# A change to a kernel

A Trainium2 kernel in raw Bass. Each change is traced through the code before it is run; then its result is given, and at the end why.

## The inputs

From the reference program:

~~~python
kernel_name = 'mk_xattn_ffn_d1_seqx_r4_190d19'
~~~

The reference program's inputs, by name, type and shape:

~~~text
x: float32 [16, 256, 256]
ctx_1024: float32 [16, 256, 256]
L0_xattn_Wq: float32 [256, 16, 64]
L0_xattn_bq: float32 [16, 64]
L0_xattn_Wk: float32 [256, 16, 64]
L0_xattn_bk: float32 [16, 64]
L0_xattn_Wv: float32 [256, 16, 64]
L0_xattn_bv: float32 [16, 64]
L0_xattn_Wo: float32 [16, 64, 256]
L0_xattn_bo: float32 [256]
L0_ffn_wq: float32 [256, 256]
L0_ffn_bq: float32 [256]
L0_ffn_wk: float32 [256, 256]
L0_ffn_bk: float32 [256]
L0_ffn_wv: float32 [256, 256]
L0_ffn_bv: float32 [256]
L0_ffn_wo: float32 [256, 256]
L0_ffn_bo: float32 [256]
L0_ffn_ln1_g: float32 [256]
L0_ffn_ln1_b: float32 [256]
L0_ffn_ln2_g: float32 [256]
L0_ffn_ln2_b: float32 [256]
L0_ffn_wr: float32 [256, 8]
L0_ffn_w1: float32 [8, 256, 1024]
L0_ffn_b1: float32 [8, 1024]
L0_ffn_w2: float32 [8, 1024, 256]
L0_ffn_b2: float32 [8, 256]
~~~

## The kernel

This version passes the check below. Parts that the changes do not touch are left out, as marked.

~~~python
from contextlib import ExitStack
import concourse.bass as bass
from concourse import mybir
F32 = mybir.dt.float32
F32R = mybir.dt.float32r
BF16 = mybir.dt.bfloat16
I32 = mybir.dt.int32
U32 = mybir.dt.uint32
ALU = mybir.AluOpType
ACT = mybir.ActivationFunctionType
AX_X = mybir.AxisListType.X
P = 128
# ... lines 13 to 15 left out
def xattn_moe(nc, x, ctx, Wq, bq, Wk, bk, Wv, bv, Wo, bo, swq, sbq, swk, sbk, swv, sbv, swo, sbo,
              g1, b1n, g2, b2n, wr, w1, b1, w2, b2, out):
    B, S, D = x.shape
    _, H, HD = Wq.shape
    E, _, F = w1.shape
    T = B * S
    C = -(-T // 4)
    KD, TT = D // P, S // P
    HT = H * HD // P
    SD = D // H
    GX, GY = H // 2, H // 4
# ... lines 27 to 29 left out
    assert S == 256 and D == 256 and HD == 64 and SD == 16 and H == 16 and E == 8 and C == 1024
    SPARE = 256
    n2_d = nc.dram_tensor("n2_rows", (T, D), F32).ap()
    gates_d = nc.dram_tensor("gate_rows", (T * 2, 1), F32).ap()
    route_d = nc.dram_tensor("route_rows", (B, P, TT * 16), F32).ap()
    qk_d = [nc.dram_tensor(f"self_{n}_rows", (H, 3, SD, S), F32).ap() for n in "qk"]
    slot_d = [nc.dram_tensor(f"slot_tokens_{j}", (E * C, 1), I32).ap() for j in range(2)]
    whole = ExitStack()
    with whole:
        def sem(name):
            return whole.enter_context(nc.semaphore(name))
# ... lines 41 to 46 left out
        Op = [psum(f"attn_out{k}") for k in range(2)]
        Dn = [psum(f"dense{k}") for k in range(2)]
# ... lines 49 to 53 left out
        g2c, b2c = keep("g2c", [P, KD]), keep("b2c", [P, KD])
        part_a = ExitStack()
        def sa(name, shape, dt=F32):
            return part_a.enter_context(nc.sbuf_tensor(name, shape, dt))
# ... lines 58 to 64 stand in the diff
        QT, KT = sa("QT", [P, HT, S]), sa("KT", [P, HT, S])
        Vx = sa("Vx", [P, TT, H, HD])
# ... lines 67 to 73 stand in the diff
        SQ, SK = sa("self_q", [P, HT, S], F32R), sa("self_k", [P, HT, S], F32R)
        Vs = sa("Vs", [P, TT, H, 2 * SD])
# ... lines 76 to 84 stand in the diff
        bqc, bkc = sa("bqc", [P, HT]), sa("bkc", [P, HT])
        columns = sa("columns", [P, 4, KD])
        sbqc, sbkc, g1c, b1c = (columns[:, k, :] for k in range(4))
        wrs = sa("wrs", [P, KD, E])
        nm = sa("neg_max", [P, TT, H])
        nmy = sa("self_neg_max", [P, TT, H])
        bvc, sbvc = nmy[:, 0, 0:HT], nmy[:, 0, HT:HT + KD]
        my = sa("shift_rows", [P, S])
        spare_ids, no_ids = (OY[:, k, 0:E * C // P].bitcast(I32) for k in range(2))
        by_tile = sa("by_tile", [P, 4, TT])
        neghalf, tok_f, rs_zn, rs_xn = (by_tile[:, k, :] for k in range(4))
        den, rcx, rcy = sa("den", [P, 2, 4]), sa("rcx", [P, 2, 4]), sa("rcy", [P, TT * 4])
        st = sa("ln_st", [P, TT, 6])
        zs, xs = ((st, sa(f"mv_{n}", [P, TT, 2]), rs) for n, rs in (("z_n1", rs_zn), ("x_n2", rs_xn)))
        stats = {"z": zs, "n1": zs, "x": xs, "n2": xs}
        R = sa("route", [P, TT, 16])
        mr = sa("masked_ranks", [P, TT, 2, E])
        eq, m1 = mr[:, 0, :, :], mr[:, 1, :, :]
        L2 = sa("L2", [P, TT, E])
        M = sa("masks", [P, TT, 2, E], BF16)
        slot, oob = L2[:, :, 0:2], L2[:, :, 2:4]
        slot_u = sa("slot_u", [P, TT, 2], U32)
        tok_i = sa("tok_i", [P, TT], I32)
# ... lines 108 to 111 left out
        w1s, w2s = sc("w1s", [P, KD, F]), sc("w2s", [P, FT, D])
        W1 = [(sc(f"W1h{k}", [P, KD, F], F32R), sc(f"W1l{k}", [P, KD, F], F32R)) for k in range(2)]
        W2 = [(sc(f"W2h{k}", [P, FT, D], F32R), sc(f"W2l{k}", [P, FT, D], F32R)) for k in range(2)]
        b1e = [sc(f"b1e{k}", [P, FT]) for k in range(2)]
        b2e = [sc(f"b2e{k}", [P, D]) for k in range(2)]
        Xg = [sc(f"Xg{k}", [P, 2, D]) for k in range(4)]
        XTf = sc("XTf", [P, KD, 256])
        XT = [(sc(f"XTh{k}", [P, KD, 256], F32R), sc(f"XTl{k}", [P, KD, 256], F32R)) for k in range(2)]
        hid = [sc(f"hid{k}", [P, 2, 256]) for k in range(2)]
        HT_ = [(sc(f"Hh{k}", [P, FT, 256], F32R), sc(f"Hl{k}", [P, FT, 256], F32R)) for k in range(2)]
        ys = [sc(f"ys{k}", [P, 2, D]) for k in range(2)]
# ... lines 123 to 139 left out
        ld_qkb, ld_small, ld_x, ld_c, ld_r = sem("ld_qkb"), sem("ld_small"), sem("ld_x"), sem("ld_c"), sem("ld_r")
# ... lines 141 to 146 left out
        mv_done = {n: sem(f"mv_{n}") for n in ("x", "z", "n1", "n2")}
        rs_done = {n: sem(f"rs_{n}") for n in ("x", "z", "n1", "n2")}
        rs_link = {n: sem(f"rs_link_{n}") for n in ("x", "z", "n1", "n2")}
        bn_link = {n: sem(f"bn_link_{n}") for n in ("x", "z", "n1", "n2")}
        ln_done = {n: sem(f"ln_{n}") for n in ("x", "z", "n1", "n2")}
        dense_full, dense_hi, dense_free = ([sem(f"dense{k}_{n}") for k in range(2)] for n in ("full", "hi", "free"))
        scoresT_full, scoresT_free = ([sem(f"scoresT{k}_{n}") for k in range(2)] for n in ("full", "exp"))
        scores_full, scores_free = ([sem(f"scores{k}_{n}") for k in range(2)] for n in ("full", "free"))
        negy_full, moved = sem("negy_full"), sem("moved")
        x_max_done, p_norm = sem("x_max_done"), sem("p_norm")
# ... lines 157 to 163 stand in the diff
        qk_stored = [[sem(f"stored_{n}{t}") for t in range(KD)] for n in "qk"]
        qk_placed = [[sem(f"placed_{n}{c}") for c in range(4)] for n in "qk"]
        shift_placed = sem("shift_placed")
        ld_self = sem("ld_self")
# ... lines 168 to 170 left out
        def split(src, w):
            return [(src, w[0], w[1])]
        def wide(buf):
            return buf.rearrange("p (k n) -> p k n", k=KD)
# ... lines 175 to 190 left out
        def first(b, n=1):
            return isinstance(b, int) and b < n
# ... lines 193 to 213 left out
        def has(b):
            return not isinstance(b, int) or 0 <= b < B
# ... lines 216 to 229 left out
        DENSE = [("P3bT", -3), ("v01", 0), ("v11", 0), ("logits", -3), ("T0", 1), ("T1", 1), ("q0", 1), ("P2T", -1),
# ... lines 231 to 234 left out
        dbank = {job: n % 2 for n, (job, _) in enumerate(DENSE)}
# ... lines 236 to 245 left out
        def dense(job):
            return Dn[dbank[job]]
        def is_full(job, i):
            return dense_full[dbank[job]], D_USE[dbank[job]].upto(job, i)
        def has_hi(job, i):
            return dense_hi[dbank[job]], D_HI[dbank[job]].upto(job, i)
        def is_free(job, i):
            return dense_free[dbank[job]], D_USE[dbank[job]].upto(job, i)
# ... lines 254 to 258 left out
        def wait_dense(pe, job, i):
            wait_before(pe, dense_free[dbank[job]], D_USE[dbank[job]].upto(job, i))
# ... lines 261 to 263 left out
        def bank(ps, n=2):
            return ps[:, :].rearrange("p (a c) -> p a c", a=n)
        ROWS = (slice(0, 64), slice(64, 128))
        def three(pe, outp, lhs, rhs, a, b, start, stop):
            pe.matmul(outp, a(lhs[0]), b(rhs[0]), start=start, stop=False)
            pe.matmul(outp, a(lhs[1]), b(rhs[0]), start=False, stop=False)
            return pe.matmul(outp, a(lhs[0]), b(rhs[1]), start=False, stop=stop)
        def project_3(pe, job, lhs, rhs):
            for j in range(2):
                for k in range(KD):
                    last = three(pe, bank(dense(job))[:, j, :], lhs, rhs, lambda m: m[:, k, j * P:(j + 1) * P],
                                 lambda m: m[:, k, :], k == 0, k == KD - 1)
            last.then_inc(dense_full[dbank[job]], 1)
        def project_f32(pe, job, lhs, rhs):
            for j in range(2):
                for k in range(KD):
                    last = pe.matmul(bank(dense(job))[:, j, :], lhs[:, k, j * P:(j + 1) * P], rhs[:, k, :],
                                     start=k == 0, stop=k == KD - 1)
            last.then_inc(dense_full[dbank[job]], 1)
        def pe_transpose_in(pe, src, dst):
            for t in range(TT):
                for k in range(KD):
                    last = pe.transpose(bank(dst)[:, k, t * P:(t + 1) * P], src[:, t, k * P:(k + 1) * P], ident[:, :])
            return last
        def pe_project(pe, job, w, act_t, t0):
            for j in range(2):
                for k in range(KD):
                    last = three(pe, bank(dense(job))[:, j, :], w, act_t,
                                 lambda m, k=k, j=j: m[:, k, (t0 + j) * P:(t0 + j + 1) * P],
                                 lambda m, k=k: m[:, k, :], k == 0, k == KD - 1)
            last.then_inc(dense_full[dbank[job]], 1)
        def pe_T(pe, i, n):
            b, job = i + 1, f"T{n}"
            if not has(b):
                return
            wait_dense(pe, job, i)
            if n == 0:
# ... lines 301 to 307 stand in the diff
                return
            wait_dense(pe, job, i)
            if n == 0:
                pe.wait_ge(*is_free("T0" if kind == "q" else "T1", i))
                if first(b):
                    pe.wait_ge(w_lo, 1 if kind == "q" else 2)
            pe_project(pe, job, *((Wqs, zT) if kind == "q" else (Wks, cT)), 2 * n)
        def pe_v(pe, i, n, half):
# ... lines 316 to 319 left out
            if first(b):
                pe.wait_ge(w_lo, 3)
            for k in range(KD):
                last = three(pe, dense(job)[:, :], cT, Wvs, lambda m: m[:, k, n * P:(n + 1) * P],
                             lambda m: m[:, k, half * 512:(half + 1) * 512], k == 0, k == KD - 1)
            last.then_inc(dense_full[dbank[job]], 1)
        def x1_batch(i, t):
            return i + 1 if t < 2 else i
        def pe_X1(pe, i, t):
# ... lines 329 to 336 left out
            for q in range(TT):
                at = slice(q * P, (q + 1) * P)
                for s, rows in enumerate(ROWS):
                    last = pe.matmul(bank(Sn[s])[:, q, :], QT[rows, t, at], KT[rows, t, :], start=True, stop=True)
# ... lines 341 to 344 left out
        def pe_Y1(pe, i, t):
# ... lines 346 to 353 left out
            for q in range(TT):
                for s in range(2):
                    rows = slice(64 * s, 64 * s + 3 * SD)
                    last = pe.matmul(bank(Sn[s])[:, q, :], SQ[rows, t, q * P:(q + 1) * P], SK[rows, t, :],
# ... lines 358 to 369 left out
        def pe_XT(pe, i, p):
            if not has(i):
                return
            pe.wait_ge(p_norm, i * GX + p + 1)
# ... lines 374 to 381 left out
        def pe_Y2(pe, i, u):
# ... lines 383 to 390 left out
            for j in range(2):
                for s in range(2):
                    rows = slice(64 * s, 64 * s + 3 * SD + 1)
                    last = pe.matmul(bank(Sp[s])[:, j, :], SK[rows, 2 * g + j, k * P:(k + 1) * P],
# ... lines 395 to 397 left out
        def pe_XAV(pe, i, p):
# ... lines 399 to 404 left out
            if p == GX // 2:
                for job in ("v01", "v11"):
                    pe.wait_ge(*is_free(job, i))
            wait_some(pe, ot_ready, b * GX + p)
            for s in range(2):
                pe.wait_ge(scoresT_free[s], ST_USE.upto(f"X{p}", i))
            for k in range(TT):
                for s, rows in enumerate(ROWS):
                    last = pe.matmul(Op[0][rows, 0:S], Vx[:, k, 2 * p + s, :], PT[:, s, k * S:(k + 1) * S],
# ... lines 414 to 416 left out
        def pe_YAV(pe, i, u):
# ... lines 418 to 427 left out
            for j in range(4):
                pe.matmul(Op[1][32 * j:32 * j + 32, 0:S], Vs[:, k, 4 * g + j, :],
                          PT[:, 2 + 2 * (u % 2) + j % 2, j // 2 * S:(j // 2 + 1) * S], start=k == 0, stop=k == TT - 1)\
                    .then_inc(y2_av, 1)
        def pe_YT(pe, i, g):
# ... lines 433 to 437 left out
            for q in range(TT):
                last = pe.transpose(dense(job)[:, q * P:(q + 1) * P], OY[:, g % 2, q * P:(q + 1) * P], ident[:, :])
            last.then_inc(dense_full[dbank[job]], 1)
        def pe_XO(pe, i, q, half):
            if not has(i):
                return
            if q == 0 and half == 0:
# ... lines 445 to 456 stand in the diff
            if not has(i - 1):
# ... lines 458 to 464 stand in the diff
            wait_dense(pe, job, i)
            if job == "P2q":
                pe.wait_ge(norm_halves, i)
                if first(i - 1):
# ... lines 469 to 473 left out
        def pe_P3aT(pe, i):
# ... lines 475 to 478 left out
            pe_transpose_in(pe, O2, dense("P3aT")).then_inc(dense_full[dbank["P3aT"]], 1)
        def pe_P3am(pe, i):
# ... lines 481 to 484 left out
            project_f32(pe, "P3am", O2T, swos)
        def pe_P3bT(pe, i):
# ... lines 487 to 489 left out
            pe.wait_ge(ln_done["n2"], i - 2)
            pe_transpose_in(pe, n2, dense("P3bT")).then_inc(dense_full[dbank["P3bT"]], 1)
        def pe_logits(pe, i):
# ... lines 493 to 496 left out
            for t in range(TT):
                for k in range(KD):
                    last = pe.matmul(dense("logits")[:, t * E:(t + 1) * E], tf[:, k, t * P:(t + 1) * P], wrs[:, k, :],
                                     start=k == 0, stop=k == KD - 1)
            last.then_inc(dense_full[dbank["logits"]], 1)
        def pe_ranks(pe, i):
# ... lines 503 to 509 left out
            o = dense("ranks")
# ... lines 511 to 513 left out
            pe.matmul(o[:, 16:32], ones_b[:, :], mm[0], start=False, stop=False)
            last = pe.matmul(o[:, 16:32], ones_b[:, :], macc[:, :], start=False, stop=True)
            last.then_inc(dense_full[dbank["ranks"]], 1)
        def pe_biases(pe):
# ... lines 518 to 524 stand in the diff
                                 start=t == 0, stop=t == KD - 1)
            last.then_inc(bias_full, 1)
        cnt_full, idsT_full = sem("cnt_full"), sem("idsT_full")
# ... lines 528 to 546 left out
        TB, MB, YB = Sp[0], [Sp[1], Sn[0], Sn[1], Op[0]], [Op[1], Dn[0]]
# ... lines 548 to 552 left out
        def c_T(pe, j, k):
# ... lines 554 to 556 left out
            if not (first(j) and k == 0):
                pe.wait_ge(xtf_ready, g)
            for q in range(2):
                for d in range(KD):
                    last = pe.transpose(bank(TB)[:, d, q * P:(q + 1) * P], Xg[r][:, q, d * P:(d + 1) * P], ident[:, :])
            last.then_inc(cx_full, 1)
        def c_M1(pe, j, k):
# ... lines 564 to 567 left out
            for c in range(4):
                if not (first(j) and k == 0):
                    pe.wait_ge(relu_done, g * 4 + c - 3)
                for i2 in range(2):
                    f = 2 * c + i2
                    for d in range(KD):
                        last = three(pe, bank(MB[c])[:, i2, :], W1[e2], XT[k % 2], lambda m: m[:, d, f * P:(f + 1) * P],
                                     lambda m: m[:, d, :], d == 0, d == KD - 1)
# ... lines 576 to 706 left out
        def _(act):
            def split_hi(tensors):
                for n in tensors:
                    act.wait_ge(ld_w[n], 16)
                    for src, h, _ in weight_parts[n][1]:
                        last = act.activation(h, src, ACT.Copy, scale=XS if n == 0 else 1.0)
                    last.then_inc(w_hi, 1)
            def T(i, n):
# ... lines 715 to 717 left out
                act.wait_ge(*is_full(job, i))
                act.activation((zT, cT)[n][0], bank(dense(job)), ACT.Copy).then_inc(dense_hi[dbank[job]], 1)
            def q(i, n):
# ... lines 721 to 723 left out
                act.wait_ge(*is_full(job, i))
                for j in range(2):
                    last = act.activation(QT[:, 2 * n + j, :], bank(dense(job))[:, j, :], ACT.Identity,
                                          bias=bqc[:, 2 * n + j:2 * n + j + 1])
                last.then_inc(dense_free[dbank[job]], 1)
            def v(i, n, half):
# ... lines 730 to 732 left out
                act.wait_ge(*is_full(job, i))
                act.activation(Vx[:, n, half * 8:half * 8 + 8, :],
                               dense(job)[:, :].rearrange("p (h c) -> p h c", c=HD), ACT.Copy)\
                   .then_inc(dense_free[dbank[job]], 1)
            def neg_y(i, half):
# ... lines 738 to 741 left out
                act.activation(my[0:H // 2, :].bitcast(F32R), Sn[0][0:H // 2, 0:S], ACT.Copy).then_inc(scores_free[0], 1)
            def x_exp(i, t):
# ... lines 744 to 747 left out
                for s in range(2):
# ... lines 749 to 754 left out
                    for q in range(TT):
                        last = act.activation(PN[:, r, s, q, :], bank(Sn[s])[:, q, :], ACT.Exp, bias=nm[:, q, h:h + 1],
                                              accum_out=den[:, r, 2 * s + q:2 * s + q + 1])
                    last.then_inc(scores_free[s], 1)
            def xt_out(i, p):
# ... lines 760 to 762 left out
                wait_some(act, x2_av, (i * GX + p) * 2)
                act.activation(PT[:, 0, :], Sp[0][:, :], ACT.Copy).then_inc(scoresT_free[0], 1)
            def ot(i, p):
# ... lines 766 to 772 stand in the diff
                    return
                for s in range(2):
                    act.wait_ge(scoresT_full[s], ST_USE.upto(f"Y{u}", i))
                    wait_some(act, y2_av, b * 32 + 4 * (u - 1))
                    act.activation(PT[:, 2 + 2 * (u % 2) + s, :], Sp[s][:, :], ACT.Exp, scale=YS).then_inc(scoresT_free[s], 1)
            def affine(job, g, c):
                for k in range(KD):
                    last = act.activation(tf[:, k, :], bank(dense(job))[:, k, :], ACT.Identity, scale=g[:, k:k + 1],
                                          bias=c[:, k:k + 1])
                return last
            def P3bT(i):
                if not has(i - 3):
                    return
                act.wait_ge(*is_full("P3bT", i))
                affine("P3bT", g2c, b2c).then_inc(dense_free[dbank["P3bT"]], 1)
            def P2T(i):
                if not has(i - 1):
                    return
                act.wait_ge(*is_full("P2T", i))
                affine("P2T", g1c, b1c).then_inc(dense_free[dbank["P2T"]], 1)
            def P2(i, job):
                if not has(i - 1):
                    return
                act.wait_ge(*is_full(job, i))
                if job == "P2v":
                    act.activation(Vs[:, :, :, 0:SD], dense(job)[:, :].rearrange("p (t h r) -> p t h r", t=TT, r=SD),
                                   ACT.Copy).then_inc(dense_free[dbank[job]], 1)
                    return
                parts, bias = (q_parts, sbqc) if job == "P2q" else (k_parts, sbkc)
                if has(i - 2):
                    for t in range(KD):
                        act.wait_ge(qk_stored[job == "P2k"][t], (i - 1) * 48)
                for j in range(2):
                    last = act.activation(parts[0][:, j, :], bank(dense(job))[:, j, :], ACT.Identity,
                                          bias=bias[:, j:j + 1])
                last.then_inc(dense_hi[dbank[job]], 1)
            def P3aT(i):
                if not has(i - 2):
                    return
                act.wait_ge(*is_full("P3aT", i))
                act.activation(O2T[:, :, :], bank(dense("P3aT")), ACT.Copy).then_inc(dense_free[dbank["P3aT"]], 1)
# ... lines 814 to 827 left out
            def body(i):
# ... lines 829 to 878 left out
                if first(i):
                    act.wait_ge(ld_self, 80)
# ... lines 881 to 884 left out
            def weights(e, e2):
# ... lines 886 to 888 left out
                act.activation(W1[e2][0][:, :, :], w1s[:, :, :], ACT.Copy).then_inc(we_hi, 1)
# ... lines 890 to 892 left out
                act.activation(W2[e2][0][:, :, :], w2s[:, :, :], ACT.Copy).then_inc(we_hi, 1)
# ... lines 894 to 902 left out
            def relu(j, k):
# ... lines 904 to 906 left out
                for c in range(5):
# ... lines 908 to 915 left out
                    if c:
                        act.wait_ge(relu_done, g * 4 + c)
                        if c == 1 and not (first(j) and k < 2):
                            act.wait_ge(m2_full, g - 1)
                        act.activation(HT_[k % 2][0][:, 2 * c - 2:2 * c, :], hid[(c - 1) % 2][:, :, :],
                                       ACT.Copy).then_inc(h_hi, 1)
# ... lines 922 to 937 left out
        def _(dve):
            def f32(ap):
                return ap.bitcast(F32)
            def split_lo(tensors):
                for n in tensors:
                    dve.wait_ge(w_hi, n + 1)
                    for src, h, low in weight_parts[n][1]:
                        if n == 0:
                            last = dve.scalar_tensor_tensor(low, src, XS, f32(h), ALU.mult, ALU.subtract)
                        else:
                            last = dve.tensor_tensor(low, src, f32(h), ALU.subtract)
                    last.then_inc(w_lo, 1)
            def ln_stats(n, src, b):
                st, mv, _ = stats[n]
                for t in range(TT):
                    last = dve.bn_stats(st[:, t, :], src[:, t, :])
# ... lines 954 to 958 left out
            def ln_apply(n, src, dst, b):
                _, mv, rs = stats[n]
                dve.wait_ge(rs_done[n], b + 1)
                for t in range(TT):
                    last = dve.tensor_scalar(dst[:, t, :], src[:, t, :], mv[:, t, 0:1], rs[:, t:t + 1],
                                             ALU.subtract, ALU.mult)
                last.then_inc(ln_done[n], 1)
            def lnx_stats(b):
                if not has(b):
                    return
                dve.wait_ge(ld_x, b * 16 + 16)
# ... lines 970 to 976 stand in the diff
                dve.wait_ge(*is_free("XOm", b))
                ln_stats("z", xb, b)
            def lnz_apply(b):
# ... lines 980 to 982 left out
                ln_apply("z", xb, z, b)
            def ln1_stats(b):
                if not has(b):
                    return
                dve.wait_ge(ln_done["z"], b + 1)
# ... lines 988 to 994 stand in the diff
                dve.wait_ge(*is_free("P3am", b + 2))
                ln_stats("n2", zk, b)
            def ln2_apply(b):
# ... lines 998 to 1000 left out
                ln_apply("n2", zk, n2, b)
            def T_lo(i, n):
# ... lines 1003 to 1007 left out
                dve.tensor_tensor(m[1], bank(dense(job)), f32(m[0]), ALU.subtract)\
                   .then_inc(dense_free[dbank[job]], 1)
            def k(i, n):
# ... lines 1011 to 1013 left out
                dve.wait_ge(*is_full(job, i))
                for t in (2 * n, 2 * n + 1):
                    last = dve.tensor_scalar(KT[:, t, :], bank(dense(job))[:, t % 2, :], bkc[:, t:t + 1], None, ALU.add)
                last.then_inc(dense_free[dbank[job]], 1)
            def x_max(i, t):
                if not has(x1_batch(i, t)):
                    return
                for s in range(2):
                    dve.wait_ge(scores_full[s], S_MAX.upto(f"X{t}", i))
                    dve.tensor_reduce(nm[:, :, 2 * t + s], bank(Sn[s]), AX_X, ALU.max, negate=True)\
                       .then_inc(x_max_done, 1)
            def y_max(i, t):
                if not has(y1_batch(i, t)):
                    return
                for s in range(2):
                    dve.wait_ge(scores_full[s], S_MAX.upto(f"Y{t}", i))
                    dve.tensor_reduce(nmy[:, :, HT * (t // 4) + 4 * s + t % 4], bank(Sn[s]), AX_X, ALU.max,
# ... lines 1031 to 1037 left out
            def xt_out(i, p, heads=(1,)):
                if not has(i):
                    return
                for s in heads:
# ... lines 1042 to 1047 stand in the diff
                    return
                dve.wait_ge(y2_av, b * 32 + 8 * g + 8)
                if first(b) and g == 0:
                    for a in zeroed:
                        dve.wait_ge(a, 16)
                if has(b - 1) or g > 1:
                    before = (f"YT{g - 2}", i) if g > 1 else (f"YT{g + 2}", i - 1)
                    dve.wait_ge(*is_full(*before))
                dve.tensor_copy(OY[:, g % 2, :], Op[1][:, 0:S]).then_inc(oy_out, 1)
            def ynorm(i, g):
# ... lines 1058 to 1060 left out
                dve.wait_ge(*is_full(job, i))
                o = bank(dense(job))[:, 0, :].rearrange("p (q a c) -> p q a c", q=TT, a=4)
                r = rcy[:, :].rearrange("p (q a) -> p q a", q=TT)
                if not first(i, 3) or g:
# ... lines 1065 to 1068 left out
                dve.tensor_tensor(O2[:, :, g * 4 * SD:(g + 1) * 4 * SD].rearrange("p q (a c) -> p q a c", a=4),
                                  o[:, :, :, 0:SD], r.unsqueeze(3).to_broadcast([P, TT, 4, SD]),
                                  ALU.mult).then_inc(dense_free[dbank[job]], 1)
            def XO_add(i):
# ... lines 1073 to 1075 left out
                dve.wait_ge(*is_full("XOm", i))
                dve.tensor_tensor(xb[:, :, :], bank(dense("XOm")), xb[:, :, :], ALU.add)\
                   .then_inc(dense_free[dbank["XOm"]], 1)
            def norm_split(i):
                if not has(i - 1):
                    return
                dve.wait_ge(*is_free("P2T", i))
                dve.tensor_copy(nT[0][:, :, :], tf[:, :, :]).then_inc(norm_hi, 1)
                dve.wait_ge(norm_hi, i)
                dve.tensor_tensor(nT[1][:, :, :], tf[:, :, :], f32(nT[0][:, :, :]), ALU.subtract)\
                   .then_inc(norm_halves, 1)
            def P2_lo(i, job):
# ... lines 1088 to 1091 left out
                for j in range(2):
                    last = dve.scalar_tensor_tensor(parts[1][:, j, :], bank(dense(job))[:, j, :],
                                                    bias[:, j:j + 1], f32(parts[0][:, j, :]),
                                                    ALU.add, ALU.subtract)
                last.then_inc(dense_free[dbank[job]], 1)
            def z1_add(i):
# ... lines 1098 to 1100 left out
                dve.wait_ge(*is_full("P3am", i))
                dve.tensor_tensor(zk[:, :, :], bank(dense("P3am")), zk[:, :, :], ALU.add)\
                   .then_inc(dense_free[dbank["P3am"]], 1)
# ... lines 1104 to 1107 left out
            def router(b, part):
# ... lines 1109 to 1112 left out
                if part == 0:
                    dve.wait_ge(*is_full("logits", b + 3))
                    if not first(b):
                        dve.wait_ge(st_r, b * 16)
                    dve.tensor_copy(R[:, :, 0:E], dense("logits")[:, 0:TT * E].rearrange("p (t e) -> p t e", e=E))\
                       .then_inc(dense_free[dbank["logits"]], 1)
# ... lines 1119 to 1135 left out
            def ranks(b, part):
# ... lines 1137 to 1139 left out
                if part == 0:
                    dve.wait_ge(*is_full("ranks", b + 3))
                    dve.wait_ge(masks_ready, b + 1)
                    dve.tensor_tensor(mr[:, :, :, :], dense("ranks")[:, 0:32].rearrange("p (t a e) -> p t a e", t=TT, a=2),
                                      M[:, :, :, :], ALU.mult).then_inc(dense_free[dbank["ranks"]], 1)
# ... lines 1145 to 1150 left out
                elif part == 1:
                    link(dve.tensor_scalar(slot[:, :, :], R[:, :, 10:12], -float(C), float(E * C), ALU.mult, ALU.add))
                    link(dve.tensor_tensor(slot[:, :, 0], slot[:, :, 0], R[:, :, 8], ALU.add))
                    link(dve.scalar_tensor_tensor(slot[:, :, 1], slot[:, :, 1], float(C - 1), R[:, :, 9],
                                                  ALU.add, ALU.subtract))
                else:
                    link(dve.tensor_scalar(oob[:, :, :], R[:, :, 8:10], float(C), FAR, ALU.is_ge, ALU.mult))
                    link(dve.tensor_tensor(slot[:, :, :], slot[:, :, :], oob[:, :, :], ALU.add))
                    if not first(b):
                        dve.wait_ge(scattered, b * 64)
                    link(dve.tensor_copy(tok_i[:, :], tok_f[:, :]))
                    link(dve.tensor_scalar(tok_f[:, :], tok_f[:, :], float(S), None, ALU.add))
# ... lines 1163 to 1188 left out
            def body(i):
# ... lines 1190 to 1192 left out
                if first(i):
                    dve.wait_ge(bias_full, 1)
                    dve.tensor_tensor(bo_r[:, :], Op[1][:, 0:D], bo_r[:, :], ALU.add)
                    dve.tensor_tensor(sbo_r[:, :], Op[1][:, D:2 * D], sbo_r[:, :], ALU.add).then_inc(bias_ready, 1)
# ... lines 1197 to 1202 stand in the diff
                T_lo(i, 0)
                T_lo(i, 1)
# ... lines 1205 to 1210 stand in the diff
                norm_split(i)
                k(i, 0)
# ... lines 1213 to 1218 stand in the diff
                xt_out(i, 3)
                ynorm(i, 0)
                P2_lo(i, "P2k")
# ... lines 1222 to 1227 stand in the diff
                ynorm(i, 1)
# ... lines 1229 to 1234 stand in the diff
                ranks(i - 3, 0)
                x_max(i, 7)
# ... lines 1237 to 1242 stand in the diff
                ynorm(i, 2)
                x_max(i, 0)
# ... lines 1245 to 1256 stand in the diff
                y_max(i, 4)
                ln2_apply(i - 2)
                XO_add(i)
                if first(i):
                    dve.wait_ge(sw_hi, 1)
                    for src, (h, low) in sw_parts:
                        last = dve.tensor_tensor(low[:, :, :], src[:, :, :].bitcast(F32), f32(h[:, :, :]), ALU.subtract)
# ... lines 1264 to 1277 left out
            link(dve.tensor_tensor(tabf[:, 0, :], tabf[:, 0, :], tabf[:, 1, :], ALU.subtract))
# ... lines 1279 to 1289 left out
            def gates():
# ... lines 1291 to 1293 left out
                dve.tensor_tensor(ex[:, :, :], Rv[:, :, 0:E], over(v1, NT), ALU.subtract).then_inc(exb_in, 1)
                dve.tensor_tensor(bb[2][:, :], v2, v1, ALU.subtract).then_inc(exb_in, 1)
# ... lines 1296 to 1313 left out
            def weights(e, e2):
                dve.wait_ge(we_hi, e * 2 + 1)
                dve.tensor_tensor(W1[e2][1][:, :, :], w1s[:, :, :], f32(W1[e2][0][:, :, :]),
                                  ALU.subtract).then_inc(we_lo, 1)
                dve.wait_ge(we_hi, e * 2 + 2)
                dve.tensor_tensor(W2[e2][1][:, :, :], w2s[:, :, :], f32(W2[e2][0][:, :, :]),
                                  ALU.subtract).then_inc(we_lo, 1)
            def xt_split(j, k):
# ... lines 1322 to 1327 left out
                dve.tensor_tensor(XT[r][1][:, :, :], XTf[:, :, :], f32(XT[r][0][:, :, :]),
                                  ALU.subtract).then_inc(xt_ready, 1)
            def hid_lo(j, k):
                g = j * 8 + k
                for c in range(4):
                    dve.wait_ge(h_hi, g * 4 + c + 1)
                    o = slice(2 * c, 2 * c + 2)
                    dve.tensor_tensor(HT_[k % 2][1][:, o, :], hid[c % 2][:, :, :], f32(HT_[k % 2][0][:, o, :]),
                                      ALU.subtract).then_inc(h_ready, 1)
# ... lines 1337 to 1365 left out
        def _(pool):
# ... lines 1367 to 1414 left out
            def xb_bias(b):
# ... lines 1416 to 1420 left out
                pool.tensor_tensor(xb[:, :, :], xb[:, :, :], both(bo_r), ALU.add).then_inc(xb_ready, 1)
# ... lines 1422 to 1427 left out
            def keep_copies(b):
# ... lines 1429 to 1433 left out
                pool.tensor_copy(xh[:, :, :], xb[:, :, :]).then_inc(xk_ready, 1)
# ... lines 1435 to 1496 left out
            def add_y(j, k):
                g, r = j * 8 + k, k % 2
                hold(pool, y_ready, g + 1)
                if not (first(j) and k == 0):
# ... lines 1501 to 1510 left out
            def body_c(j):
                for k in range(8):
# ... lines 1513 to 1519 left out
                    elif not first(j):
# ... lines 1521 to 1526 left out
        def _(sp):
            def small(dst, src):
                sp.dma_start(dst, src, allow_slow_non_contiguous=True).then_inc(ld_small, 16)
# ... lines 1530 to 1534 left out
            def tokens(a, b):
                return rows(a.rearrange("(b s) d -> b s d", s=S), b)
            def load_x(b):
                sp.dma_start(xt[:, :, :], rows(x, b)).then_inc(ld_x, 16)
            def load_c(b):
                sp.dma_start(ct[:, :, :], rows(ctx, b)).then_inc(ld_c, 16)
            def load_r(b):
                sp.dma_start(xb[:, :, :], rows(x, b)).then_inc(ld_r, 16)
            load_x(0)
            load_c(0)
            def load_weights(tensors):
                for n in tensors:
                    (dst, src), _ = weight_parts[n]
                    sp.dma_start(dst, src).then_inc(ld_w[n], 16)
            load_weights(range(3))
# ... lines 1550 to 1556 stand in the diff
            small(sbo_r[:, :], sbo.partition_broadcast(P))
            for src, dst in ((sbq, sbqc), (sbk, sbkc), (sbv, sbvc)):
                small(dst[:, :], src.rearrange("(t p) -> p t", p=P))
            for src, dst in ((g1, g1c), (b1n, b1c), (g2, g2c), (b2n, b2c)):
# ... lines 1561 to 1567 stand in the diff
            sp.wait_ge(spare_ready, 1)
            for a, ids in enumerate((no_ids, spare_ids)):
                sp.dma_start(slot_d[a].rearrange("(p c) a -> p (c a)", p=P), ids).then_inc(zeroed[a], 16)
            sp.dma_start(out[T:T + SPARE, :].rearrange("(t p) d -> p t d", p=P), O2[:, :, :]).then_inc(spare_zeroed, 16)
# ... lines 1572 to 1578 left out
            def move_held(i):
# ... lines 1580 to 1582 left out
                if has(b - 1):
                    hold(sp, st_base, b * 16)
                    hold(sp, ln_done["n2"], b)
# ... lines 1586 to 1589 left out
            def store_qk(i, n):
# ... lines 1591 to 1594 left out
                for t in range(KD):
                    for k in range(3):
                        sp.dma_start(qk_d[n].rearrange("(t h) b r q -> t b h r q", t=KD)[t, k],
                                     pt[order[k]][:, t, :].bitcast(F32)).then_inc(qk_stored[n][t], 16)
            def place_qk(i, c):
# ... lines 1600 to 1606 left out
                for n, dst in enumerate((SQ, SK)):
                    sp.wait_ge(qk_stored[n][c // 2], b * 48 + 48)
                    for s in range(2):
                        sp.dma_start(dst[64 * s:64 * s + 3 * SD, at, :].bitcast(F32),
                                     qk_d[n].rearrange("(t s) b r q -> s (b r) t q", s=2)[s][:, at, :])\
                            .then_inc(qk_placed[n][c], 16)
            def body(i):
                move_held(i)
# ... lines 1615 to 1620 stand in the diff
                place_qk(i, 0)
                place_qk(i, 1)
                if has(i):
# ... lines 1624 to 1632 stand in the diff
                    sp.dma_start(route_d[i - 3] if isinstance(i, int) else
                                 route_d[bass.ds(i - 3, 1), :, :].rearrange("a p c -> (a p) c"),
                                 R[:, :, :].rearrange("p t c -> p (t c)")).then_inc(st_r, 16)
                place_qk(i, 3)
                place_shifts(i, 0)
                if has(i - 2):
                    sp.wait_ge(ln_done["n2"], i - 1)
# ... lines 1640 to 1656 left out
            def load_expert(e, e2):
                if not first(e):
                    sp.wait_ge(we_lo, e * 2 - 1)
                sp.dma_start(w1s[:, :, :], at(w1, e, "a (k p) f -> p (a k) f")).then_inc(ld_w1, 16)
                if not first(e):
                    sp.wait_ge(we_lo, e * 2)
                sp.dma_start(w2s[:, :, :], at(w2, e, "a (f p) d -> p (a f) d")).then_inc(ld_w2, 16)
                if not first(e, 2):
# ... lines 1665 to 1702 left out
~~~

## The check

Each version is built for the chip and then run in the instruction-level simulator with its race detector on. The run must end, and the outputs must be finite and agree with the reference within bounds. A version can fail by a data race, a semaphore race, a deadlock, NaN or inf, wrong values, a read of memory that it has not written, or a refusal by the build. The simulator fills memory that was never written with NaN and refuses most reads of bytes that still belong to an earlier tile.

## Change 1, to the kernel above

~~~diff
--- before.py
+++ after.py
@@ -58,7 +58,7 @@
         def pair(name, shape):
             return sa(name + "_hi", shape, F32R), sa(name + "_lo", shape, F32R)
         Wqs, Wks, Wvs = (pair(n, [P, KD, H * HD]) for n in ("Wq", "Wk", "Wv"))
-        Wos = sa("Wo", [P, HT, D])
+        Wos = pair("Wo", [P, HT, D])
         swos = sa("swo", [P, KD, D])
         swqs, swks, swvs = (pair(n, [P, KD, D]) for n in ("swq", "swk", "swv"))
         nT = pair("norm_T", [P, KD, S])
@@ -67,7 +67,7 @@
         ZC = sa("inputs_T", [P, 8, S], F32R)
         zT = ZC[:, 0:2, :], ZC[:, 2:4, :]
         cT = ZC[:, 4:6, :], ZC[:, 6:8, :]
-        OT = sa("OT", [P, HT, S])
+        OT = pair("OT", [P, HT, S])
         q_parts, k_parts = pair("q_parts", [P, KD, S]), pair("k_parts", [P, KD, S])
         PN = sa("P_rows", [P, 2, 2, TT, S])
         PT = sa("PT", [P, 6, TT * S])
@@ -76,9 +76,11 @@
         OY = sa("self_out_T", [P, 2, S])
         O2 = sa("O2", [P, TT, D])
         tf = sa("affine_T", [P, KD, S])
-        O2T = sa("O2T", [P, KD, S])
-        xt, ct, tn, xb = (sa(n, [P, TT, D]) for n in ("xt", "ct", "tn", "xb"))
+        O2T = tf
+        xt, ct, xb = (sa(n, [P, TT, D]) for n in ("xt", "ct", "xb"))
+        n1 = O2
         four = sa("rows", [P, 4 * TT, D])
+        Wo_f = four[:, :, :]
         z, zk, xk, n2 = (four[:, TT * k:TT * k + TT, :] for k in range(4))
         zh, xh = sa("z_held", [P, TT, D]), sa("x_held", [P, TT, D])
         bo_r, sbo_r = sa("bo_r", [P, D]), sa("sbo_r", [P, D])
@@ -157,7 +159,8 @@
         x2_av, y2_av = sem("x2_av"), sem("y2_av")
         rec_x, rec_y = sem("rec_x"), sem("rec_y")
         oy_out = sem("oy_out")
-        ot_ready = sem("ot_ready")
+        ot_hi, ot_ready = sem("ot_hi"), sem("ot_ready")
+        wo_hi, wo_lo = sem("wo_hi"), sem("wo_lo")
         bq_scaled = sem("bq_scaled")
         xb_ready, zk_ready, xk_ready, base_ready = sem("xb_ready"), sem("zk_ready"), sem("xk_ready"), sem("base_ready")
         st_base, st_n2, st_r = sem("st_base"), sem("st_n2"), sem("st_r")
@@ -301,7 +304,7 @@
                 pe.wait_ge(ln_done["x"], b + 1)
             else:
                 pe.wait_ge(ld_c, (b + 1) * 16)
-            pe_transpose_in(pe, (tn, ct)[n], dense(job)).then_inc(dense_full[dbank[job]], 1)
+            pe_transpose_in(pe, (xt, ct)[n], dense(job)).then_inc(dense_full[dbank[job]], 1)
         def pe_qk(pe, i, kind, n):
             b, job = i + 1, f"{kind}{n}"
             if not has(b):
@@ -445,12 +448,12 @@
                 wait_dense(pe, "XOm", i)
                 pe.wait_ge(ot_ready, i * GX + GX // 2)
                 if first(i):
-                    pe.wait_ge(ld_self, 80)
+                    pe.wait_ge(wo_lo, 1)
             if q == 0 and half == 1:
                 pe.wait_ge(ot_ready, i * GX + GX)
             for t in range(half * HT // 2, (half + 1) * HT // 2):
-                last = pe.matmul(bank(dense("XOm"))[:, q, :], OT[:, t, q * P:(q + 1) * P], Wos[:, t, :],
-                                 start=t == 0, stop=t == HT - 1)
+                last = three(pe, bank(dense("XOm"))[:, q, :], OT, Wos, lambda m: m[:, t, q * P:(q + 1) * P],
+                             lambda m: m[:, t, :], t == 0, t == HT - 1)
             if q == TT - 1 and half == 1:
                 last.then_inc(dense_full[dbank["XOm"]], 1)
         def pe_P2T(pe, i):
@@ -458,7 +461,7 @@
                 return
             wait_dense(pe, "P2T", i)
             pe.wait_ge(ln_done["n1"], i)
-            pe_transpose_in(pe, tn, dense("P2T")).then_inc(dense_full[dbank["P2T"]], 1)
+            pe_transpose_in(pe, n1, dense("P2T")).then_inc(dense_full[dbank["P2T"]], 1)
         def pe_P2(pe, i, job):
             if not has(i - 1):
                 return
@@ -518,7 +521,7 @@
             pe.wait_ge(ld_small, 16 * SMALL)
             pe.wait_ge(ld_self, 80)
             for t in range(HT):
-                pe.matmul(Op[1][:, 0:D], bvc[:, t:t + 1].to_broadcast([P, P]), Wos[:, t, :],
+                pe.matmul(Op[1][:, 0:D], bvc[:, t:t + 1].to_broadcast([P, P]), Wo_f[:, t, :],
                           start=t == 0, stop=t == HT - 1)
             for t in range(KD):
                 last = pe.matmul(Op[1][:, D:2 * D], sbvc[:, t:t + 1].to_broadcast([P, P]), swos[:, t, :],
@@ -766,7 +769,11 @@
                 if not has(i):
                     return
                 act.wait_ge(x2_av, (i * GX + p) * 2 + 2)
-                act.activation(OT[:, p, :], Op[0][:, 0:S], ACT.Copy).then_inc(ot_ready, 1)
+                if first(i) and p == 0:
+                    act.wait_ge(ld_self, 80)
+                    act.activation(Wos[0][:, :, :], Wo_f, ACT.Copy).then_inc(wo_hi, 1)
+                    act.wait_ge(wo_lo, 1)
+                act.activation(OT[0][:, p, :], Op[0][:, 0:S], ACT.Copy).then_inc(ot_hi, 1)
             def y_exp(i, u):
                 b = i - 2
                 if not has(b):
@@ -970,7 +977,7 @@
                 ln_stats("x", xt, b)
             def lnx_apply(b):
                 if has(b):
-                    ln_apply("x", xt, tn, b)
+                    ln_apply("x", xt, xt, b)
             def lnz_stats(b):
                 if not has(b):
                     return
@@ -988,7 +995,7 @@
                 ln_stats("n1", z, b)
             def ln1_apply(b):
                 if has(b):
-                    ln_apply("n1", z, tn, b)
+                    ln_apply("n1", z, n1, b)
             def ln2_stats(b):
                 if not has(b):
                     return
@@ -1042,6 +1049,14 @@
                     dve.wait_ge(scoresT_full[s], ST_USE.upto(f"X{p}", i))
                     wait_some(dve, x2_av, (i * GX + p) * 2)
                     dve.tensor_copy(PT[:, s, :], Sp[s][:, :]).then_inc(scoresT_free[s], 1)
+            def ot_lo(i, p):
+                if not has(i):
+                    return
+                if first(i) and p == 0:
+                    dve.wait_ge(wo_hi, 1)
+                    dve.tensor_tensor(Wos[1][:, :, :], Wo_f, f32(Wos[0][:, :, :]), ALU.subtract).then_inc(wo_lo, 1)
+                dve.wait_ge(ot_hi, i * GX + p + 1)
+                dve.tensor_tensor(OT[1][:, p, :], Op[0][:, 0:S], f32(OT[0][:, p, :]), ALU.subtract).then_inc(ot_ready, 1)
             def y_out_T(i, g):
                 b = i - 2
                 if not has(b):
@@ -1197,6 +1212,7 @@
                 lnz_apply(i - 1)
                 router(i - 3, 0)
                 x_rec(i, 2)
+                ot_lo(i, 0)
                 ln1_stats(i - 1)
                 y_max(i, 5)
                 xt_out(i, 1)
@@ -1205,6 +1221,7 @@
                 x_max(i, 3)
                 ln1_apply(i - 1)
                 x_rec(i, 3)
+                ot_lo(i, 1)
                 y_out_T(i, 0)
                 y_max(i, 6)
                 xt_out(i, 2)
@@ -1213,6 +1230,7 @@
                 x_max(i, 4)
                 router(i - 3, 1)
                 x_rec(i, 4)
+                ot_lo(i, 2)
                 P2_lo(i, "P2q")
                 y_max(i, 7)
                 router(i - 3, 2)
@@ -1222,6 +1240,7 @@
                 x_max(i, 5)
                 router(i - 3, 3)
                 x_rec(i, 5)
+                ot_lo(i, 3)
                 y_out_T(i, 1)
                 lnx_stats(i + 2)
                 xt_out(i, 4)
@@ -1229,6 +1248,7 @@
                 x_max(i, 6)
                 lnx_apply(i + 2)
                 x_rec(i, 6)
+                ot_lo(i, 4)
                 y_max(i, 0)
                 k(i, 1)
                 xt_out(i, 5)
@@ -1237,6 +1257,7 @@
                 ranks(i - 3, 1)
                 k(i, 2)
                 x_rec(i, 7)
+                ot_lo(i, 5)
                 y_out_T(i, 2)
                 y_max(i, 1)
                 xt_out(i, 6)
@@ -1245,12 +1266,14 @@
                 k(i, 3)
                 ranks(i - 3, 2)
                 x_rec(i, 0)
+                ot_lo(i, 6)
                 y_out_T(i, 3)
                 y_max(i, 2)
                 xt_out(i, 7)
                 ynorm(i, 3)
                 x_max(i, 1)
                 x_rec(i, 1)
+                ot_lo(i, 7)
                 y_max(i, 3)
                 z1_add(i)
                 ln2_stats(i - 2)
@@ -1550,7 +1573,7 @@
             for dst, src in ((bqc, bq), (bkc, bk)):
                 sp.dma_start(dst[:, :], src.rearrange("(t a) d -> (a d) t", a=2), allow_slow_non_contiguous=True)\
                     .then_inc(ld_qkb, 16)
-            sp.wait_ge(ln_done["x"], 1)
+            sp.wait_ge(*is_full("T0", -1))
             load_x(1)
             small(bvc[:, :], bv.rearrange("(t a) d -> (a d) t", a=2))
             small(bo_r[:, :], bo.partition_broadcast(P))
@@ -1561,7 +1584,7 @@
                 small(dst[:, :], src.rearrange("(k p) -> p k", p=P))
             small(wrs[:, :, :], wr.rearrange("(k p) e -> p k e", p=P))
             assert count[0] == SMALL, count[0]
-            for dst, src in ((Wos[:, :, :], Wo.rearrange("h d n -> (h d) n")), (swos[:, :, :], swo),
+            for dst, src in ((Wo_f[:, :, :], Wo.rearrange("h d n -> (h d) n")), (swos[:, :, :], swo),
                              *((m[:, :, :].bitcast(F32), w) for (m, _), w in zip(sw_parts, (swq, swk, swv)))):
                 sp.dma_start(dst, by_row(src)).then_inc(ld_self, 16)
             sp.wait_ge(pool_rest, 1)
@@ -1615,6 +1638,9 @@
                 if has(i + 2):
                     sp.wait_ge(*is_full("T1", i))
                     load_c(i + 2)
+                    if has(i + 1):
+                        sp.wait_ge(*is_full("T0", i))
+                        load_x(i + 2)
                 store_qk(i, 0)
                 place_shifts(i, 1)
                 store_qk(i, 1)
@@ -1624,9 +1650,6 @@
                     if has(i - 1):
                         sp.wait_ge(xk_ready, i)
                     load_r(i)
-                if has(i + 3):
-                    sp.wait_ge(ln_done["x"], i + 3)
-                    load_x(i + 3)
                 place_qk(i, 2)
                 if has(i - 3):
                     sp.wait_ge(slots_ready, i - 2)
~~~

### Trace

1. Hunks in order.
- Allocation: `Wos` and `OT` become F32R pairs. `O2T = tf`, `n1 = O2`, `tn` is removed, and `Wo_f = four[:, :, :]`.
- Semaphores: `ot_hi`, `wo_hi` and `wo_lo` are added.
- PE: T0 reads `xt`, XOm runs `three` and waits `wo_lo`, P2T reads `n1`, and the bias matmuls read `Wo_f`.
- ACT: `ot` writes `OT[0]`, and the first call splits Wo.
- DVE: x is normalised in place, n1 goes to O2, and `ot_lo` is called eight times per body.
- SP: `load_x(1)` waits for T0(-1), Wo goes to `Wo_f`, `load_x(i + 2)` is added beside `load_c(i + 2)`, and the `load_x(i + 3)` block is removed.

2. Space.
- Large part-A buffers: W pairs 49152, Wos 16384, swos 2048, sw pairs 12288, nT 4096, QT/KT 16384, Vx 8192, ZC 8192, OT 16384, parts 8192, PN 8192, PT 12288, SQ/SK 16384, Vs 4096, OY/O2/tf 6144, xt/ct/xb 6144, `four` 8192, zh/xh 4096, bias rows 2048. These come to 208896 bytes.
- The printed small tensors (`my` 1024 and the rest) add about 2056, giving about 210952 per partition.
- The Trainium skill's SBUF page leaves about 208 KiB, 212992 bytes, after the DMA scratch. Some 1,900 bytes remain for the `keep` tensors, most of whose lines are left out. An fp32 identity takes 512 and a bf16 ones block 256. No overrun is shown.

3. Shapes of the split. HT is 8, so `Wo_f` is [128, 8, 256] and matches `Wos[0]` and `four` (4*TT = 8). `three` gets both halves of OT and Wos in F32R, with slices [128,128] and [128,256]. Start is set only at t = 0 and stop only at t = 7, once per q. ACT and DVE write the halves and f32 views are used for the subtraction. All of this is legal.

4. Does anything overwrite `Wo_f` before its three readers finish?
- The PE bias matmuls finish before `bias_full`, on which DVE waits. ACT's copy increments `wo_hi`, and DVE's subtraction is in `ot_lo(0, 0)`.
- The first printed writer of `four` is `lnz_apply(0)`, in DVE body 1. Its `lnz_stats(0)` waits for `is_free("XOm", 0)`, and XOm(0) waits for `wo_lo`. The order holds.
- Whether another startup user staged data in `four` lies in left-out lines.

5. ACT and DVE handshake.
- For batch 0, p = 0, ACT waits x2_av 2 and ld_self 80, increments `wo_hi` to 1 and waits `wo_lo` 1. DVE waits `wo_hi` 1, subtracts and increments `wo_lo`. ACT then writes OT[0], and DVE waits ot_hi 1.
- For batch 3, p = 4, DVE waits for 29 and ACT has posted 29. The last, batch 15 p = 7, uses 128 on both sides.
- XAV(p) waits on `ot_ready`, which DVE now posts after both reads of Op[0], so the PSUM bank is free by then. ACT and DVE touch Op[0] one after the other.
- ACT's order between `ot` and `x_exp` is left out.

6. Is `tf` safe as O2T?
- `norm_split(i)` reads tf and posts `norm_halves`. PE waits for that in P2q, and P3aT needs the later ynorm results, so ACT's O2T write follows.
- P3am(i) reads it. The next P3bT waits for n2 of the batch, whose `ln2_stats` waits `is_free("P3am", ...)`. Both directions are ordered.

7. Is O2 safe as n1?
- `ln1_apply(i - 1)` precedes P2T(i). `norm_split(i)` waits `is_free("P2T", i)` before DVE reaches `ynorm(i, 0)`, so n1 is consumed first.
- P3aT(i) is finished before `z1_add(i)` passes `is_full("P3am", i)`, which precedes the next body's `ln1_apply`.
- At the start, SP's DMA from O2 to the spare rows increments `spare_zeroed`. The first n1 write comes in body 1, earlier than the old first O2 write in body 2, and no printed line before it waits on `spare_zeroed`. No wait on `spare_zeroed` is shown there, so this stays open as a possible race.

8. x loads before the change. Printed calls are `load_x(0)`, `load_x(1)` and, in the body, `load_x(i + 3)` under `has(i + 3)`. A body with i = 0 loads x(3). Batch 2 therefore needed either a body call at i = -1 or a call in left-out lines. `load_c` points the same way: `load_c(0)` is printed, and the body's `load_c(i + 2)` gives c(1) only at i = -1.

9. x loads after the change, body at -1. `has(1)` holds, so T1(-1) is awaited and `load_c(1)` issued. Then `if has(i + 1)` is has(0), true because B = 4096/256 = 16. SP waits T0(-1), already met by the prologue's wait, and issues `load_x(1)` again. The prologue had issued `load_x(1)` into the same `xt`. No wait between them on SP names `ld_x` or `ln_done["x"]`.

10. Effects. The first load brings `ld_x` to 32, which meets `dve.wait_ge(ld_x, b * 16 + 16)` for b = 1. No printed line shows that DVE has read xt and written it in place before the second DMA writes the same bytes. The two DMAs also write the same bytes; the Trainium skill's DMA page says nothing orders two DMAs short of a wait on the first's semaphore. Both feed `ld_x`. Later batches run 16 ahead: x(2) completes at 64, while batch 2's wait is 48, so stats can start before x(2) lands.

11. The other possibility: no body at -1, and left-out lines load x(2).
- Those lines are untouched, so body 0 loads x(2) a second time, again with counts shifted.
- A wait there on ln x alone would not hold the first write back from T0(0)'s reads of `xt`. Formerly `tn` held those rows.
- The middle trips alone are sound: body 5 waits T0(5), which read batch 6, then loads x(7), and `lnx_stats(7)` follows in that body.
- The last load is body 13, x(15).

12. One correction to step 9: the DVE block `if first(i)` would repeat its bias add at -1 and 0 if DVE ran both, so which startup route is used is not settled. Both routes give a doubled load by the count in step 8.

13. Weighing. The doubled x load ranks first: whichever way batch 2 was fetched before, the new body repeats a load into `xt`, likely unordered with another access of it. The `spare_zeroed` question comes second. Shifted `ld_x` counts and wrong values would follow from the same fault. The forecast is a data race on `xt`; the residual doubt is the unseen startup driver.

Verdict before the run: it fails with a data race (chance of passing: 27 in 100).

### Result

The version failed with a data race.

~~~text
RaceCondition: Single-core race (core 0)
READ(xt) without proper synchronization with prior op WRITE(xt) that updates ld_x to 48, but this READ only waited on ld_x >= 32. The prior op is SDMA packets on HWDGE queue of SP (qSPDynamicHW) engines 0,1,2,3,4,5,6,7,8,9,10,11,12,13,14,15 (#28 on engine 0).
Prior Instruction I-15880 :  SP DMACopy wait:S[dense0_full]>=1 out=[dt.float32@xt_set:[[512, 128], [256, 2], [1, 256]]] in=[dt.float32@in_x_set+65536:[[256, 128], [32768, 2], [1, 256]]] queue=qSPDynamicHW mode=Copy oob_is_err=True cce_op=AluOpType.bypass single_packet=False ant_dge_precooked=True  update:S[ld_x]+=16
Current Instruction I-265 :  PE Matmult wait:S[ln_x]>=2 out=[dt.float32@dense0_set:[[512, 128], [1, 128]]] in=[dt.float32@ident_set:[[128, 128], [1, 128]], dt.float32@xt_set:[[512, 128], [1, 128]]] start_tensor_calc=True stop_tensor_calc=True is_transpose=True tile_size=(128, 128) tile_position=(0, 0) 
~~~

## Trying a fix

Step 9 found it: message I-15880 is body -1's repeated `load_x(1)`, raising `ld_x` to 48; I-265 is T0(0). The body must load x(2) first, so its guard becomes `has(i)`. Step 7's open `spare_zeroed` order is likely missing and is supplied before the first n1 write.

~~~diff
--- before.py
+++ after.py
@@ -996,4 +996,6 @@
             def ln1_apply(b):
                 if has(b):
+                    if first(b):
+                        dve.wait_ge(spare_zeroed, 16)
                     ln_apply("n1", z, n1, b)
             def ln2_stats(b):
@@ -1639,5 +1641,5 @@
                     sp.wait_ge(*is_full("T1", i))
                     load_c(i + 2)
-                    if has(i + 1):
+                    if has(i):
                         sp.wait_ge(*is_full("T0", i))
                         load_x(i + 2)
~~~

Body -1 now loads only c(1). Body 0 loads x(2) after T0(0) has read batch 1, and body 13 loads x(15), so batch b again completes at 16b + 16. The added wait needs one startup DMA, which SP issues before its bodies, so it should not deadlock. A fault in left-out uses of `four`, O2 or `OT` could still show. Chance of passing: 77 in 100.

The patched version passed the check.

The run confirms the count: with `has(i)` no `load_x(1)` is repeated, and the check finds no further fault; the patched version was not run on a chip. That hunk cures the fault and keeps the change whole. The `spare_zeroed` wait was a guess at left-out lines, called "likely missing" with no message to show it. It may add order that is not needed.

## Why change 1 failed

Rule, from the message and the code: a read and a write of the same bytes must be ordered one way or the other, and a count that an earlier load already meets does not order it after a later load. The DMA page gives the completion semaphore as the order for DMAs.

In the passing kernel, `load_x(i + 3)` at i = -1 fetched batch 2, after `ln_done["x"]` reached 2, and PE read `tn`.

A chip could be harmed too (not run): the late DMA can put raw x back over normalised rows before or during the transpose.

The trace in hindsight. Steps 8 to 10 decided it: the batch count gave a body at -1 as one of two routes, has(0) true, a second `load_x(1)`, and a wait of 32 that the prologue's loads already meet. The message names PE's read; the trace named DVE's access and the two DMAs, pairs that no run names.

Step 11's other route and step 12's doubt rested on left-out lines; the message settles them for SP, whose body does run at -1. Step 7's `spare_zeroed` question is not settled by the patched version's pass: that version keeps `n1 = O2` but adds a wait there.

To carry over. When the distance of a prefetch changes, here from `i + 3` to `i + 2` in a loop whose body also runs at -1, list each prologue load and each first-trip load by batch, and compare the semaphore totals with the readers' waits.
